# A change to a kernel

A Trainium2 kernel in raw Bass. Each change is traced through the code before it is run; then its result is given, and at the end why.

## The inputs

The reference program's inputs, by name, type and shape:

~~~text
L0_attn_x: float32 [2, 2048, 256]
L0_attn_norm_w: float32 [256]
L0_attn_in_proj_w: float32 [1024, 256]
L0_attn_conv_w: float32 [512, 4]
L0_attn_conv_b: float32 [512]
L0_attn_x_proj_w: float32 [48, 512]
L0_attn_dt_proj_w: float32 [512, 16]
L0_attn_dt_proj_b: float32 [512]
L0_attn_A_log: float32 [512, 16]
L0_attn_D: float32 [512]
L0_attn_out_proj_w: float32 [256, 512]
L0_ffn_w1_w: float32 [1024, 256]
L0_ffn_w1_s: float32 [1024]
L0_ffn_w2_w: float32 [1024, 256]
L0_ffn_w2_s: float32 [1024]
L0_ffn_h1_w: float32 [1024, 1024]
L0_ffn_h1_s: float32 [1024]
L0_ffn_h2_w: float32 [1024, 1024]
L0_ffn_h2_s: float32 [1024]
L0_ffn_w3_w: float32 [256, 1024]
L0_ffn_w3_s: float32 [256]
~~~

## The kernel

This version passes the check below. Parts that the changes do not touch are left out, as marked.

~~~python
from contextlib import ExitStack
import concourse.bass as bass
from concourse import mybir
ALU = mybir.AluOpType
ACT = mybir.ActivationFunctionType
AX = mybir.AxisListType
F32 = mybir.dt.float32
F32R = mybir.dt.float32r
I32 = mybir.dt.int32
P = 128
T = 256
TT = T // P
# ... lines 13 to 15 left out
class Steps:
    def __init__(self, sem, names):
        self.sem, self.names = sem, list(names)
        self.per_chunk = len(self.names)
    def at(self, chunk, name):
        return chunk * self.per_chunk + (2 * self.per_chunk + self.names.index(name) + 1)
    def piece(self, chunk, index):
        return chunk * (16 * self.per_chunk) + index * 16 + (2 * self.per_chunk + 1) * 16
def build(nc, x, in_proj, x_proj, dt_proj, out_proj, w1, w2, h1, h2, w3, cols, w3_s, out):
# ... lines 25 to 29 left out
    DT, KM, HM = DI // P, DM // P, HID // P
# ... lines 31 to 33 left out
    at, col_at = 0, {}
    for name, width in (("conv_w", DT * CONV), ("conv_b", DT), ("dt_b", DT), ("D", DT), ("A_log", DT * N),
                        ("norm_w", KM), ("w1_s", HM), ("w2_s", HM), ("h1_s", HM), ("h2_s", HM)):
# ... lines 37 to 42 left out
    with ctx:
# ... lines 44 to 47 left out
        def sem(name):
            return ctx.enter_context(nc.semaphore(name))
# ... lines 50 to 82 left out
        all_stats = sb("stats", [P, 3, TT, 6])
# ... lines 84 to 91 left out
        S = [sb(f"S{i}", [P, DT, T]) for i in range(3)]
# ... lines 93 to 97 left out
        first_decay = sb("first_decay", [P, N, DT])
        carried = sb("carried", [P, N, DT])
        zeros = sb("zeros", [P, DT])
        xt = sb("xt", [P, TT, DM])
        o = sb("o", [P, TT, DM])
        x1_both = sb("x1", [P, 2, TT, DM])
        x1 = [x1_both[:, i, :, :] for i in range(2)]
        xf_hi = sb("xf_hi", [P, KM, T], F32R)
        Rw = sb("Rw", [P, HM, T])
        Ghi = sb("Ghi", [P, HM, T], F32R)
        Glo = sb("Glo", [P, HM, T], F32R)
        xf_lo = sb("xf_lo", [P, KM, T], F32R)
        xfT_hi, xfT_lo = xf_hi[:, :, :], xf_lo[:, :, :]
        mr = [sb(f"mr{i}", [P, 2, TT]) for i in range(2)]
        tsm = sb("tsm", [P, 12, TT])
        fsm = sb("fsm", [P, 6, TT])
        SC = HID
        w_piece = sb("w_piece", [P, 2 * P])
        STAGES = [(w, src, k) for w, src, n in ((w_1, w1, KM), (w_2, w2, KM), (w_h1, h1, HM), (w_h2, h2, HM))
                  for k in range(n)] + [(w_3, w3, k) for k in range(0, HM, SC // DM)]
        inexact = sb("inexact", [1, 1])
        some_inexact = sb("some_inexact", [1, 1], I32)
        LAYER_PIECES = HM * HM // 2
        TAIL_PIECES = 2 * HM + LAYER_PIECES
        END_PIECES = LAYER_PIECES + TT * HM
        dA = [pb(f"dA{i}", [P, 2, T]) for i in range(2)]
        sT = [pb(f"sT{i}", [P, DI]) for i in range(TT)]
        hP = [pb(f"hP{i}", [P, 2, T]) for i in range(2)]
        fP = [pb(f"fP{i}", [P, 2, T]) for i in range(2)]
        def c_(name, i, n=1):
            return col[:, col_at[name] + i:col_at[name] + i + n]
        B_ORDER = [(i + HM // 4) % (HM // 2) for i in range(HM // 2)]
        ahead_vec = Steps(sem("ahead_vec"), ["x_stats", "x_aggr"])
        head_vec = Steps(sem("head_vec"),
                         ["z0", "z1", "tap0", "tap1", "tap2",
                          "sum", "res", "delta"])
        scan_vec = Steps(sem("scan_vec"),
                         [f"{k}{n}" for n in range(N) for k in ("d01_", "d23_")])
        acc_vec = Steps(sem("acc_vec"), [f"y{t}_{n}" for n in range(N) for t in range(TT)])
# ... lines 137 to 143 stand in the diff
        decay_act = Steps(sem("decay_act"), [f"{k}{n}" for n in range(N) for k in ("e01_", "e23_")])
        carry_act = Steps(sem("carry_act"), [f"h{n}" for n in range(N)])
        tail_act = Steps(sem("tail_act"),
# ... lines 147 to 154 stand in the diff
                        ["yT0", "yT1", "out", "xfT"] + [f"a{i}" for i in range(HM // 2)] + [f"b{i}" for i in B_ORDER]
                        + [f"h1_{m}" for m in range(HM)])
        end_pe = Steps(sem("end_pe"), [f"h2_{m}" for m in range(HM)] + ["w3"])
        head_pool = Steps(sem("head_pool"), ["first_rate", "X"])
        ROOT = ["minus", "w", "h", "g", "s", "sw", "n", "r", "nmr"]
        head_ln = Steps(sem("head_ln"), ["minus", "w1", "v", "w", "h", "g", "s", "sw", "n", "r", "nmr", "mr"])
        tail_ln = Steps(sem("tail_ln"), [f"{s}_{k}" for s in "ox" for k in ROOT])
        end_ln = Steps(sem("end_ln"), ROOT)
        carry_pool = Steps(sem("carry_pool"), ["low", "high"])
        scan_pool = Steps(sem("scan_pool"), [f"{k}{n}" for n in range(N) for k in ("product", "dBu")])
        tail_pool = Steps(sem("tail_pool"), ["x1", "lo0_1", "lo0_0"])
        end_pool = Steps(sem("end_pool"), ["lo1_0", "lo1_1", "lo2_0", "lo2_1", "out", "sum"])
        xh_in = Steps(sem("xh_in"), ["dma"] * 15 + ["landed"])
        xt_in = Steps(sem("xt_in"), ["dma"] * 15 + ["landed"])
        b_stored = Steps(sem("b_stored"), ["dma"] * 15 + ["landed"])
        b_in = [Steps(sem(f"b_in{i}"), range(LOADS // 2)) for i in range(2)]
        out_stored = Steps(sem("out_stored"), ["dma"] * 15 + ["landed"])
        tail_piece_in = Steps(sem("tail_piece_in"), range(TAIL_PIECES))
        tail_piece_used = Steps(sem("tail_piece_used"), range(TAIL_PIECES))
        end_piece_in = Steps(sem("end_piece_in"), range(END_PIECES))
        end_piece_used = Steps(sem("end_piece_used"), range(END_PIECES))
        M = range(HM)
        last_pe = Steps(sem("last_pe"),
                        ["yT0", "yT1", "out0", "out1"] + [f"e2_{m}" for m in M[:7]] + ["xfT", "e2_7", "e3"]
                        + [f"{k}{m}" for m in M for k in "ab"] + [f"f1_{m}" for m in M] + [f"f2_{m}" for m in M]
                        + ["f3_0", "f3_1"])
        last_act = Steps(sem("last_act"),
                         ["o_base", "e1_low", "e1_hi_low", "e1_mid", "e1_hi_mid"]
                         + [f"e1_{k}{m}" for m in (6, 7) for k in "gh"] + ["e2_g0", "e2_h0", "o_norm"]
                         + [f"e2_{k}{m}" for m in (1, 2, 3) for k in "gh"] + ["xf"]
                         + [f"e2_{k}{m}" for m in (4, 5, 6) for k in "gh"] + ["xf_hi", "e2_g7", "e2_h7", "ab_g0"]
                         + [s for m in M[1:] for s in (f"ab_g{m}", f"ab_h{m - 1}")] + ["ab_h7"]
                         + [f"f{i}_{k}{m}" for i in (1, 2) for m in M for k in "gh"])
        last_vec = Steps(sem("last_vec"),
                         ["y_d0", "y_d1", "yz0", "yz1", "e1_lo6", "e1_lo7", "o_add", "o_stats", "o_aggr", "e2_lo0",
                          "x1", "x_stats", "x_aggr"] + [f"e2_lo{m}" for m in range(1, 7)] + ["xf_lo", "e2_lo7", "ab_p0"]
                         + [s for m in M[1:] for s in (f"ab_p{m}", f"ab_lo{m - 1}")]
                         + ["ab_lo7", "e_scaled", "e_stats", "e_aggr", "f1_lo0", "f1_lo1", "e_norm", "e_sum"]
# ... lines 193 to 221 left out
        staging = [Rw[:, i * HM // 2:(i + 1) * HM // 2, :].rearrange("p a b -> p (a b)") for i in range(2)]
# ... lines 223 to 227 left out
        STAGE_BUF = [s % 7 if s < 20 else s - 20 for s in range(S_COUNT)]
        STAGE_USE = [STAGE_BUF[:s].count(STAGE_BUF[s]) for s in range(S_COUNT)]
        ON_POOL = (3, 4, 5, 6, 7)
        ROUND_AT = {0: (12,), 1: (13,), 2: (14,), 3: (15,), 4: (16,), 5: (17,), 6: (18,), 7: (19,), 10: (20,), 15: (21,)}
        MARK_AT = {0: (9,), 1: (10,), 2: (11,), 4: (12,), 5: (13,), 6: (14,), 7: (15,), 8: (16,), 9: (17,), 10: (18,),
                   11: (19,), 12: (20,), 18: (21,)}
        FIRST_BODY = 9
        counts = fP[0][0:1, :, :].rearrange("p a b -> p (a b)")
        def start(eng, *steps):
            for s in steps:
                eng.sem_inc(s.sem, 2 * s.per_chunk)
        def iterate(engine, body):
            body(0, 0, 0, scan=True, head=True)
            body(1, 1, 1, scan=True, head=True, tail=True)
            for c in range(2, CHUNKS - 1):
                body(c, c % 2, c % 3, scan=True, head=True, tail=True, end=True,
                     seq_start=(c % PER_SEQ == 0), head_seq_start=((c + 1) % PER_SEQ == 0))
            body(CHUNKS - 1, 1, (CHUNKS - 1) % 3, scan=True, tail=True, end=True)
        HALVES = 2 * N
        def rows_ahead(c, hs, late):
            return ([c + 1] if c < 2 and hs == 3 else []) + ([c + 2] if 1 <= c < CHUNKS - 2 and hs == late else [])
        def stages_at(c, hs, table):
            return table.get(hs, ()) if isinstance(c, int) and c == 0 else ()
        def slot(third, n):
            return (n + third) % 3
        def slot_before(c, n):
            return (c, n - 3) if n >= 3 else (c - 1, n - 3 + N)
        USES = (["yT0", "yT1", "out"] + [f"h2_{m}" for m in range(2, HM)] + ["xfT", "w3"] + [f"a{i}" for i in range(HM // 2)]
                + [f"b{i}" for i in B_ORDER] + [f"h1_{m}" for m in range(HM)])
        def ring(par, use):
            return fP[(par + USES.index(use)) % 2]
        def last_reader(c, use, tail=True, end=True):
            def reader(c, name):
                if name[:2] == "yT":
                    return tail_vec, c - 1, f"yz{name[2]}"
                if name == "out":
                    return tail_vec, c - 1, "o_add"
                if name == "xfT":
                    return tail_vec, c - 1, "xf_lo"
# ... lines 267 to 273 stand in the diff
            assert len(USES) % 2 == 1
            at = USES.index(use) - 2
            while at >= 0:
                of_end = USES[at] == "w3" or USES[at].startswith("h2")
                if end if of_end else tail:
                    return reader(c, USES[at])
                at -= 2
            return reader(c - 1, USES[at + len(USES)])
        def bank_h2(gp, m):
            return hP[m] if m < 2 else ring(gp, f"h2_{m}")
        LAST = CHUNKS - 1
        def is_last(f):
            return isinstance(f, int) and f == LAST - 1
        LAST_USES = ([f"e2_{m}" for m in M[:7]] + ["xfT", "e2_7"] + [f"{k}{m}" for m in M for k in "ab"]
                     + [f"f1_{m}" for m in M] + [f"f2_{m}" for m in M])
        LAST_BANKS = ([sT[t][:, :].rearrange("p (a b) -> p a b", a=2) for t in range(TT)]
                      + [dA[i][:, :, :] for i in range(2)])
        def last_bank(use):
            return LAST_BANKS[LAST_USES.index(use) % 4]
        def last_free(use):
            i = LAST_USES.index(use) - 4
            if i < 0:
                return (last_vec, "o_add") if i >= -2 else (last_vec, "yz1")
            name = LAST_USES[i]
            if name == "xfT":
                return last_vec, "xf_lo"
            if name[0] == "b":
                return last_vec, f"ab_p{name[1]}"
            if name[0] == "a":
                return last_act, f"ab_g{name[1]}"
            return last_act, f"{name[:3]}h{name[3]}"
        def last_hi(second, k):
            return last_set[2 + k // DT][:, k % DT, :] if second else Ghi[:, k, :]
        def last_lo(second, k):
            return last_set[k // DT][:, k % DT, :] if second else Glo[:, k, :]
        e_out, f_out = e_sp[:, 0:2, :], e_sp[:, 2:4, :]
        block = ctx.enter_context(nc.Block())
        @block.sync
        def _(sp):
# ... lines 313 to 353 left out
            def body(c, par, third, scan=False, head=False, tail=False, end=False, prepare=False,
# ... lines 355 to 370 left out
                if tail:
                    with sp.If(some_lo[0] != 0):
                        if end:
                            for t in range(TT):
                                with sp.Fori(0, HM) as k:
                                    sp.wait_ge(end_piece_used.sem,
                                               end_piece_used.at(c - 2, 0) - 1 + LAYER_PIECES + t * HM + k)
                                    sp.dma_start(w_piece[:, :], w3.rearrange("(k p) n -> k p n", p=P)[k])\
# ... lines 379 to 395 left out
                if end:
                    sp.wait_ge(end_pool.sem, end_pool.at(c - 2, "sum"))
# ... lines 398 to 402 left out
            def stream_end(g):
# ... lines 404 to 408 left out
                for t in range(TT):
                    with sp.Fori(0, HM) as k:
                        sp.wait_ge(end_piece_used.sem, end_piece_used.at(g, 0) - 1 + LAYER_PIECES + t * HM + k)
                        sp.dma_start(w_piece[:, :], w3.rearrange("(k p) n -> k p n", p=P)[k])\
# ... lines 413 to 435 left out
        def _(pool):
            start(pool, last_pool, last_ln, head_ln, tail_ln, end_ln, head_pool, carry_pool, scan_pool, tail_pool, end_pool)
# ... lines 438 to 448 left out
            def root(steps, c, names, w, g, s, r):
# ... lines 450 to 453 left out
                pool.tensor_tensor(r, w, half, ALU.mult).then_inc(steps.sem, 1)
                pool.tensor_tensor(g, w, half, ALU.pow).then_inc(steps.sem, 1)
                pool.wait_ge(steps.sem, steps.at(c, g_))
                pool.tensor_tensor(s, g, g, ALU.mult).then_inc(steps.sem, 1)
                pool.wait_ge(steps.sem, steps.at(c, s_))
                pool.tensor_tensor(s, s, r, ALU.mult).then_inc(steps.sem, 1)
# ... lines 460 to 462 left out
                pool.tensor_tensor(r, s, g, ALU.mult).then_inc(steps.sem, 1)
                pool.wait_ge(steps.sem, steps.at(c, r_))
            def normal(steps, c, mark, mv, sm, row):
                w, g, s, m = (sm[:, i, :] for i in range(row + 2, row + 6))
                names = [mark + k for k in ROOT]
                pool.tensor_tensor(m, mv[:, :, 0], minus_one, ALU.mult).then_inc(steps.sem, 1)
                pool.tensor_tensor(w, mv[:, :, 1], ln_eps, ALU.add).then_inc(steps.sem, 1)
                root(steps, c, names[1:8], w, g, s, sm[:, row, :])
                pool.tensor_tensor(sm[:, row + 1, :], m, sm[:, row, :], ALU.mult).then_inc(steps.sem, 1)
            def front(c, par, third, n):
# ... lines 473 to 482 left out
                pool.tensor_tensor(s[:, :, :], X[par][:, :, :], row[:, None, :].broadcast_to([P, DT, T]),
                                   ALU.mult).then_inc(scan_pool.sem, 1)
                pool.wait_ge(scan_pool.sem, scan_pool.at(c, f"product{n}"))
                pool.tensor_tensor(s[:, :, 0], s[:, :, 0], carried[:, n, :], ALU.add).then_inc(scan_pool.sem, 1)
            def carry_in(c, half, first):
# ... lines 488 to 494 left out
                def decayed():
# ... lines 496 to 498 left out
                    pool.tensor_tensor(carried[:, rows, :], carry[:, rows, :], first_decay[:, rows, :],
                                       ALU.mult).then_inc(carry_pool.sem, 1)
# ... lines 501 to 511 left out
            def head_factors(h):
                    w, g, s, m = hsm[:, 4:6, :], hsm[:, 6:8, :], hsm[:, 8:10, :], hsm[:, 10, :]
                    rows = hsm[:, 0:4, :].rearrange("p (a b) t -> p a b t", b=2)
                    pool.tensor_tensor(m, hmv[:, :, 0], minus_one, ALU.mult).then_inc(head_ln.sem, 1)
                    pool.tensor_tensor(w[:, 0, :], hmv[:, :, 1], ln_eps, ALU.add).then_inc(head_ln.sem, 1)
                    pool.tensor_tensor(w[:, 1, :], hmv[:, :, 1], both_scale, ALU.mult).then_inc(head_ln.sem, 1)
# ... lines 518 to 520 left out
                    pool.tensor_tensor(rows[:, :, 1, :], m[:, None, :].broadcast_to([P, 2, TT]), rows[:, :, 0, :],
                                       ALU.mult).then_inc(head_ln.sem, 1)
            def head_step(h, hp, hs, first):
# ... lines 524 to 529 left out
                if hs == 28:
# ... lines 531 to 533 left out
                    pool.tensor_tensor(first_decay[:, :, :], A[:, :].rearrange("p (d n) -> p n d", n=N),
                                       delta[hp][:, None, :, 0].broadcast_to([P, N, DT]),
                                       ALU.mult).then_inc(head_pool.sem, 1)
                    pool.tensor_tensor(X[hp][:, :, :], delta[hp][:, :, :], uc[hp][:, :, :],
                                       ALU.mult).then_inc(head_pool.sem, 1)
                if hs == 29:
                    carry_in(h, 0, first)
            def low_part(act_steps, c, name, half):
                rows = slice(half * HM // 2, (half + 1) * HM // 2)
                pool.wait_ge(act_steps.sem, act_steps.at(c, name))
                return pool.tensor_tensor(Glo[:, rows, :], Rw[:, rows, :], Ghi[:, rows, :].bitcast(F32), ALU.subtract)
# ... lines 545 to 557 left out
            def end_step(g, gp, hs):
                if hs in (0, 1):
                    low_part(tail_act, g, f"hi1_{hs}", hs).then_inc(end_pool.sem, 1)
                if hs in (12, 13):
                    low_part(end_act, g, f"hi2_{hs - 12}", hs - 12).then_inc(end_pool.sem, 1)
                if hs == 16:
                    pool.wait_ge(end_act.sem, end_act.at(g, "w3"))
                    pool.wait_ge(late_in, 16 * LATE)
                    pool.tensor_tensor(o[:, :, :], o[:, :, :], s_3[:, None, :].broadcast_to([P, TT, DM]),
                                       ALU.mult).then_inc(end_pool.sem, 1)
                if hs == 18:
                    pool.wait_ge(end_vec.sem, end_vec.at(g, "aggr"))
                    normal(end_ln, g, "", fmv, fsm, 0)
                if hs == 23:
                    pool.wait_ge(end_act.sem, end_act.at(g, "norm"))
                    pool.tensor_tensor(x1[gp][:, :, :], x1[gp][:, :, :], o[:, :, :], ALU.add).then_inc(end_pool.sem, 1)
            def body(c, par, third, scan=False, head=False, tail=False, end=False, prepare=False,
                     seq_start=None, head_seq_start=None):
                for hs in range(HALVES):
# ... lines 577 to 583 left out
                    for h in rows_ahead(c, hs, 20):
# ... lines 585 to 610 left out
            for q in range(2):
                wait_first(first_vec, f"X{q}")
                d = slice(2 * q, 2 * q + 2)
                p_ = pool.tensor_tensor(S[0][:, d, :], X[0][:, d, :],
                                        Bs[:, 0, 0, :][:, None, :].broadcast_to([P, 2, T]), ALU.mult)
# ... lines 616 to 622 left out
            for name, rows, dst, free in (("low", slice(0, 4), last_set[0][:, :, :], (tail_vec, "yz1")),
# ... lines 624 to 627 left out
                pool.tensor_tensor(dst, Rw[:, rows, :], hi.bitcast(F32), ALU.subtract).then_inc(last_pool.sem, 1)
# ... lines 629 to 637 left out
        def _(pe):
            start(pe, first_pe, last_pe, head_pe, turn_pe, tail_pe, end_pe, tail_piece_used, end_piece_used)
# ... lines 640 to 686 left out
            def head_step(h, hp, hs):
                if hs == 8:
                    pe.wait_ge(head_act.sem, head_act.at(h, "hn"))
                    pe.wait_ge(head_vec.sem, head_vec.at(h - 1, "delta"))
                    if h >= 3:
                        pe.wait_ge(end_act.sem, end_act.at(h - 3, "h2_1"))
# ... lines 693 to 728 left out
            def keep_warm(f, fp, count):
                steps, chunk, name = last_reader(f + 1, "h1_0")
                pe.wait_ge(steps.sem, steps.at(chunk, name))
                for _ in range(count):
                    pe.matmul(ring(1 - fp, "h1_0")[:, 0, 0:P], ident[:, :], ident[:, :], start=True, stop=True)
            def branch(f, fp, which, i, stream):
# ... lines 735 to 739 left out
                for t in range(2):
                    m = 2 * i + t
                    mm = split_products(ring(1 - fp, name)[:, t, :], (w_1, w_2)[which], slice(m * P, (m + 1) * P),
# ... lines 743 to 745 left out
            def hidden1_first(f, fp):
# ... lines 747 to 749 left out
                for k in range(HM // 2, HM):
                    for half in (Ghi, Glo):
                        pe.matmul(ring(1 - fp, "h1_0")[:, 0, :], w_h1[:, k, 0:P], half[:, k, :],
                                  start=(k == HM // 2 and half is Ghi), stop=False)
            def hidden1_second(f, fp):
                pe.wait_ge(tail_pool.sem, tail_pool.at(f, "lo0_0"))
                for k in range(HM // 2):
                    for half in (Ghi, Glo):
                        mm = pe.matmul(ring(1 - fp, "h1_0")[:, 0, :], w_h1[:, k, 0:P], half[:, k, :],
                                       start=False, stop=(k == HM // 2 - 1 and half is Glo))
                mm.then_inc(tail_pe.sem, 1)
            def hidden1(f, fp, m, stream):
# ... lines 762 to 771 left out
                split_products(ring(1 - fp, f"h1_{m}")[:, 0, :], w_h1, slice(m * P, (m + 1) * P), Ghi, Glo,
                               [(k + HM // 2) % HM for k in range(HM)],
                               tail_piece_used, tail_piece_in, f, piece if stream else None, second).then_inc(tail_pe.sem, 1)
            def hidden2(g, gp, m, stream, tail):
                second = None
                if m == 0:
                    pe.wait_ge(end_pool.sem, end_pool.at(g, "lo1_0"))
                    second = end_pool.sem, end_pool.at(g, "lo1_1")
                if m < 2:
                    pe.wait_ge(head_vec.sem, head_vec.at(g + 2, "delta"))
                else:
                    steps, chunk, name = last_reader(g + 2, f"h2_{m}", tail=tail)
                    pe.wait_ge(steps.sem, steps.at(chunk, name))
                split_products(bank_h2(gp, m)[:, 0, :], w_h2, slice(m * P, (m + 1) * P), Ghi, Glo, range(HM),
                               end_piece_used, end_piece_in, g, m * (HM // 2) if stream else None, second)\
                    .then_inc(end_pe.sem, 1)
# ... lines 788 to 794 left out
            def hidden2_low(g, m):
                pe.wait_ge(end_pool.sem, end_pool.at(g, "lo1_0"))
                for k in range(HM // 2):
                    pe.matmul(hP[m][:, 0, :], w_h2[:, k, m * P:(m + 1) * P], Glo[:, k, :], start=False, stop=False)
            def hidden2_second(g, m):
                pe.wait_ge(end_pool.sem, end_pool.at(g, "lo1_1"))
# ... lines 801 to 804 left out
                mm.then_inc(end_pe.sem, 1)
            def last_product(g, gp, stream, tail):
                steps, chunk, name = last_reader(g + 2, "w3", tail=tail)
                pe.wait_ge(steps.sem, steps.at(chunk, name))
                bank = ring(gp, "w3")
                toks = [slice(t * P, (t + 1) * P) for t in range(TT)]
                if stream:
                    pe.wait_ge(end_pool.sem, end_pool.at(g, "lo2_1"))
# ... lines 813 to 820 left out
                    pe.nop().then_inc(end_pe.sem, 1)
                    return
                for t in range(TT):
                    for half in range(2):
                        pe.wait_ge(end_act.sem, end_act.at(g, f"hi2_{half}"))
                        for k in range(half * HM // 2, (half + 1) * HM // 2):
                            pe.matmul(bank[:, t, :], Ghi[:, k, toks[t]], w_3[:, k, :], start=(k == 0), stop=False)
                    for half in range(2):
                        pe.wait_ge(end_pool.sem, end_pool.at(g, f"lo2_{half}"))
# ... lines 830 to 832 left out
                mm.then_inc(end_pe.sem, 1)
            def tail_step(f, fp, hs):
                if hs == 2:
                    for i in range(2):
                        steps, chunk, name = last_reader(f + 1, f"yT{i}")
                        pe.wait_ge(steps.sem, steps.at(chunk, name))
                        for t in range(TT):
                            pe.wait_ge(acc_vec.sem, acc_vec.at(f, f"y{t}_{N - 1}"))
                            for d in range(2):
                                mm = pe.transpose(ring(1 - fp, f"yT{i}")[:, d, t * P:(t + 1) * P],
                                                  acc[:, t, (2 * i + d) * P:(2 * i + d + 1) * P], ident[:, :])
                        mm.then_inc(tail_pe.sem, 1)
                if hs == 3:
# ... lines 846 to 848 left out
                    for t in range(TT):
                        mm = products(ring(1 - fp, "out")[:, t, :], lambda k: z[fp][:, k, t * P:(t + 1) * P],
                                      lambda k: w_out[:, k, :], DT)
                    mm.then_inc(tail_pe.sem, 1)
                if hs == 12:
# ... lines 854 to 856 left out
                    for k in range(KM):
                        for t in range(TT):
                            mm = pe.transpose(ring(1 - fp, "xfT")[:, k, t * P:(t + 1) * P],
# ... lines 860 to 883 left out
            def end_step(g, gp, hs, tail):
                if hs == 4:
                    with pe.If(some_lo[0] != 0):
                        for m in range(2):
                            hidden2(g, gp, m, True, tail)
# ... lines 889 to 891 left out
                if 5 <= hs < 11:
                    with pe.If(some_lo[0] != 0):
                        hidden2(g, gp, hs - 3, True, tail)
                    with pe.Else():
                        hidden2(g, gp, hs - 3, False, tail)
                if hs == 15:
                    with pe.If(some_lo[0] != 0):
                        last_product(g, gp, True, tail)
                    with pe.Else():
                        last_product(g, gp, False, tail)
# ... lines 902 to 1095 left out
        def _(act):
            start(act, first_act, last_act, head_act, decay_act, carry_act, tail_act, end_act, b_stored, b_in[0], b_in[1])
# ... lines 1098 to 1101 left out
            act.activation(A[:, :], c_("A_log", 0, DT * N), ACT.Exp).then_inc(A_made, 1)
# ... lines 1103 to 1170 left out
            def head_step(h, hp, hs, first):
# ... lines 1172 to 1174 left out
                if hs == 9:
                    act.wait_ge(head_pe.sem, head_pe.at(h, "hT"))
                    for k in range(KM):
                        a = act.activation(hT[:, k, :], hP[0][:, k, :], ACT.Copy, scale=c_("norm_w", k))
# ... lines 1179 to 1185 left out
                if hs == 14:
                    act.wait_ge(head_act.sem, head_act.at(h, "u1"))
                    for d in range(DT):
                        u = hP[(d // 2 + 1) % 2][:, d % 2, :]
                        a = act.activation(u, u, ACT.Identity,
                                           scale=c_("conv_w", d * CONV + CONV - 1), bias=c_("conv_b", d))
# ... lines 1192 to 1226 left out
            def silus(h, hp, f, fp, head, tail):
                if tail:
                    act.wait_ge(tail_act.sem, tail_act.at(f, f"a{HM - 1}"))
                    for i in (1, 0):
                        half = slice(i * HM // 2, (i + 1) * HM // 2)
                        act.activation(Rw[:, half, :], Rw[:, half, :], ACT.Silu).then_inc(tail_act.sem, 1)
# ... lines 1233 to 1241 left out
            def tail_step(f, fp, hs):
                if hs == 2:
                    act.wait_ge(xt_in.sem, xt_in.at(f, "landed"))
                    act.wait_ge(end_pool.sem, end_pool.at(f - 2, "sum"))
# ... lines 1246 to 1252 left out
                if hs == 14:
                    act.wait_ge(tail_pe.sem, tail_pe.at(f, "xfT"))
                    act.copy(xfT_hi, ring(1 - fp, "xfT")[:, :, :]).then_inc(tail_act.sem, 1)
                if hs in (16, 17):
                    if hs == 16:
                        act.wait_ge(end_pool.sem, end_pool.at(f - 1, "lo2_1"))
                    for i in (2 * hs - 32, 2 * hs - 31):
                        act.wait_ge(tail_pe.sem, tail_pe.at(f, f"a{i}"))
                        for t in range(2):
                            m = 2 * i + t
                            act.activation(Rw[:, m, :], ring(1 - fp, f"a{i}")[:, t, :], ACT.Copy,
                                           scale=c_("w1_s", m)).then_inc(tail_act.sem, 1)
                if hs in (19, 22):
                    half = 1 if hs == 19 else 0
                    rows = slice(half * HM // 2, (half + 1) * HM // 2)
                    if hs == 19:
                        act.wait_ge(end_pe.sem, end_pe.at(f - 1, "w3"))
                    act.wait_ge(tail_vec.sem, tail_vec.at(f, f"b{(half + 1) * HM // 2 - 1}"))
                    act.copy(Ghi[:, rows, :], Rw[:, rows, :]).then_inc(tail_act.sem, 1)
                if 25 <= hs < (31 if is_last(f) else 32):
                    m = hs - 25
                    if m == 0:
                        act.wait_ge(tail_pool.sem, tail_pool.at(f, "lo0_0"))
                    scaled(f, tail_act, tail_pe, f"h1_{m}", m, ring(1 - fp, f"h1_{m}"), c_("h1_s", m))
                if hs == 31 and not is_last(f):
                    m = HM - 1
                    gelu(f, tail_act, f"h1_{HM // 2 - 1}", 0)
                    scaled(f, tail_act, tail_pe, f"h1_{m}", m, ring(1 - fp, f"h1_{m}"), c_("h1_s", m))
                    round_half(f, tail_act, "gelu1_0", 0)
                    gelu(f, tail_act, f"h1_{m}", 1)
                    act.preload_act_table_set(LN_EXP)
            def scaled(c, steps, products, name, m, bank, scale):
                act.wait_ge(products.sem, products.at(c, name))
                act.activation(Rw[:, m, :], bank[:, 0, :], ACT.Copy, scale=scale).then_inc(steps.sem, 1)
            def gelu(c, steps, done, half):
                rows = slice(half * HM // 2, (half + 1) * HM // 2)
                act.wait_ge(steps.sem, steps.at(c, done))
                act.activation(Rw[:, rows, :], Rw[:, rows, :], ACT.Gelu).then_inc(steps.sem, 1)
            def round_half(c, steps, done, half):
                rows = slice(half * HM // 2, (half + 1) * HM // 2)
                act.wait_ge(steps.sem, steps.at(c, done))
                act.copy(Ghi[:, rows, :], Rw[:, rows, :]).then_inc(steps.sem, 1)
            def end_step(g, gp, hs):
                if hs == 0:
# ... lines 1297 to 1312 stand in the diff
                    act.copy(o[:, :, :], ring(gp, "w3")[:, :, :]).then_inc(end_act.sem, 1)
                if hs == 19:
                    act.wait_ge(end_ln.sem, end_ln.at(g, "nmr"))
                    normed(o, o, fsm, 0).then_inc(end_act.sem, 1)
            def body(c, par, third, scan=False, head=False, tail=False, end=False, prepare=False,
                     seq_start=None, head_seq_start=None):
                for hs in range(HALVES):
                    n = hs // 2
                    if head and hs == 24:
                        head_step(c + 1, 1 - par, hs, prepare if head_seq_start is None else head_seq_start)
                    if scan and hs % 2 == 0 and n > 0:
                        keep(c, third, n - 1)
                    if tail and hs == 0:
                        keep(c - 1, (third + 2) % 3, N - 1)
                    if scan and n + 1 < N:
                        front(c, par, n + 1, hs % 2)
                    if head and hs >= HALVES - 2:
                        front(c + 1, 1 - par, 0, hs % 2)
                    if tail and hs == 19:
                        tail_step(c - 1, 1 - par, hs)
                    if end:
                        end_step(c - 2, par, hs)
                    if tail and hs not in (19, 22):
                        tail_step(c - 1, 1 - par, hs)
                    if head and hs != 24:
                        head_step(c + 1, 1 - par, hs, prepare if head_seq_start is None else head_seq_start)
                    if tail and hs == 22:
                        tail_step(c - 1, 1 - par, hs)
                    if scan and hs % 4 == 1 and hs < 24:
                        load_B(c, par, 2 + hs // 4)
                    if hs == 18:
                        silus(c + 1, 1 - par, c - 1, 1 - par, head, tail)
                    for s in stages_at(c, hs, ROUND_AT):
                        round_stage(s)
            def wait_first(steps, name):
                act.wait_ge(steps.sem, steps.at(0, name))
            act.wait_ge(ident_made, 3)
            act.copy(ones_r[:, :], ones[:, :]).then_inc(ones_rounded, 1)
# ... lines 1351 to 1357 left out
            for k in range(KM):
                a = act.activation(hT[:, k, :], hP[0][:, k, :], ACT.Copy, scale=c_("norm_w", k))
# ... lines 1360 to 1362 left out
            for q in range(2):
# ... lines 1364 to 1366 left out
                for i in range(2):
                    d = 2 * q + i
                    a = act.activation(hP[1 - q][:, i, :], hP[1 - q][:, i, :], ACT.Identity,
                                       scale=c_("conv_w", d * CONV + CONV - 1), bias=c_("conv_b", d))
# ... lines 1371 to 1384 left out
            for q in range(2):
                wait_first(first_pe, f"d{q}")
                for i in range(2):
                    d = 2 * q + i
                    act.activation(delta[0][:, d, :], hP[q][:, i, :], ACT.Relu, bias=c_("dt_b", d))
                    a = act.activation(hP[q][:, i, :], hP[q][:, i, :], ACT.Abs, bias=c_("dt_b", d))
# ... lines 1391 to 1412 left out
            def gelu_tile(done, layer, m, bank, scale, second):
                act.wait_ge(*done)
                act.activation(Rw[:, m, :], bank, ACT.Gelu, scale=scale).then_inc(last_act.sem, 1)
                act.activation(last_hi(second, m), bank, ACT.Gelu, scale=scale).then_inc(last_act.sem, 1)
            def e2(m):
# ... lines 1418 to 1421 left out
                gelu_tile((last_pe.sem, last_pe.at(0, f"e2_{m}")), "e2", m, last_bank(f"e2_{m}")[:, 0, :],
                          c_("h2_s", m), False)
            act.preload_act_table_set("gelu_and_others")
            act.wait_ge(xt_in.sem, xt_in.at(LAST, "landed"))
            act.wait_ge(end_pool.sem, end_pool.at(LAST - 2, "sum"))
            normed(o, xt, mr[1], 0).then_inc(last_act.sem, 1)
            act.wait_ge(scan_pool.sem, scan_pool.at(LAST - 1, f"dBu{N - 1}"))
            for name, a, b, dst in (("low", 0, 4, last_set[2][:, :, :]), ("mid", 4, 6, last_set[3][:, 0:2, :])):
                act.wait_ge(tail_act.sem, tail_act.at(LAST - 1, f"h1_{b - 1}"))
                act.activation(Rw[:, a:b, :], Rw[:, a:b, :], ACT.Gelu).then_inc(last_act.sem, 1)
                wait_last(last_act, f"e1_{name}")
                act.copy(dst, Rw[:, a:b, :]).then_inc(last_act.sem, 1)
            for m in (6, 7):
                gelu_tile((tail_pe.sem, tail_pe.at(LAST - 1, f"h1_{m}")), "e1", m, ring(1, f"h1_{m}")[:, 0, :],
                          c_("h1_s", m), True)
# ... lines 1437 to 1450 left out
            for m in range(HM + 1):
                if m < HM:
                    wait_last(last_pe, f"a{m}")
                    act.activation(Rw[:, m, :], last_bank(f"a{m}")[:, 0, :], ACT.Silu,
                                   scale=c_("w1_s", m)).then_inc(last_act.sem, 1)
                if m > 0:
                    wait_last(last_vec, f"ab_p{m - 1}")
                    act.copy(last_hi(True, m - 1), Rw[:, m - 1, :]).then_inc(last_act.sem, 1)
            act.preload_act_table_set("gelu_and_others")
            for i, scale in ((1, "h1_s"), (2, "h2_s")):
                wait_last(last_vec, "ab_lo7" if i == 1 else "f1_lo7")
                for m in range(HM):
                    gelu_tile((last_pe.sem, last_pe.at(0, f"f{i}_{m}")), f"f{i}", m,
                              last_bank(f"f{i}_{m}")[:, 0, :], c_(scale, m), i == 2)
        @block.vector
        def _(dve):
            start(dve, ahead_vec, first_vec, last_vec, head_vec, scan_vec, acc_vec, tail_vec, end_vec)
# ... lines 1468 to 1480 left out
            def stats(steps, c, names, src, stat, mv):
# ... lines 1482 to 1489 left out
            def back(c, third, n, half):
# ... lines 1491 to 1495 left out
                a = dve.tensor_tensor_scan(pair, dA[half][:, :, :].rearrange("p d t -> p (d t)"), pair, 0.0,
                                           ALU.mult, ALU.add)
                a.then_inc(scan_vec.sem, 1)
            def gather(c, par, n, t):
                dve.wait_ge(turn_pe.sem, turn_pe.at(c, f"t{t}_{n}"))
                y, w = acc[:, t, :], CT[par][:, t, n:n + 1]
                if n == 0:
                    dve.wait_ge(head_act.sem, head_act.at(c, "ct"))
                    dve.wait_ge(tail_pe.sem, tail_pe.at(c - 1, "yT1"))
                    a = dve.tensor_scalar(y, sT[t][:, :], w, None, ALU.mult)
                else:
                    dve.wait_ge(acc_vec.sem, acc_vec.at(c, f"y{t}_{n - 1}"))
                    a = dve.scalar_tensor_tensor(y, sT[t][:, :], w, y, ALU.mult, ALU.add)
                a.then_inc(acc_vec.sem, 1)
            def head_step(h, hp, hs):
                if hs in (12, 13):
# ... lines 1512 to 1517 left out
                    dve.tensor_scalar(z[hp][:, 2 * q:2 * q + 2, :], hP[(q + 1) % 2][:, :, :], 1.0, None,
                                      ALU.mult).then_inc(head_vec.sem, 1)
                if hs in (16, 17, 18):
# ... lines 1521 to 1525 left out
                    for d in range(DT):
                        u = hP[(d // 2 + 1) % 2][:, d % 2, :]
                        a = dve.scalar_tensor_tensor(u, u_ext[:, d, k:k + T], c_("conv_w", d * CONV + k), u,
                                                     ALU.mult, ALU.add)
# ... lines 1530 to 1543 left out
                if hs == 27:
                    dve.wait_ge(head_act.sem, head_act.at(h, "l"))
                    for q in range(2):
                        d = slice(2 * q, 2 * q + 2)
                        a = dve.tensor_tensor(delta[hp][:, d, :], hP[q][:, :, :], X[hp][:, d, :], ALU.subtract)
                    a.then_inc(head_vec.sem, 1)
            def split_input(f, fp):
                dve.wait_ge(tail_act.sem, tail_act.at(f, "xf_hi"))
                dve.tensor_tensor(xfT_lo, ring(1 - fp, "xfT")[:, :, :], xfT_hi.bitcast(F32),
                                  ALU.subtract).then_inc(tail_vec.sem, 1)
            def tail_step(f, fp, hs, head):
                if hs == 1:
                    for i in range(2):
                        dve.wait_ge(tail_pe.sem, tail_pe.at(f, f"yT{i}"))
                        for d in (2 * i, 2 * i + 1):
                            y = ring(1 - fp, f"yT{i}")[:, d % 2, :]
                            a = dve.scalar_tensor_tensor(y, uc[fp][:, d, :], c_("D", d), y, ALU.mult, ALU.add)
                        a.then_inc(tail_vec.sem, 1)
                    for i in range(2):
                        dve.wait_ge(tail_vec.sem, tail_vec.at(f, f"y_d{i}"))
                        dve.tensor_tensor(z[fp][:, 2 * i:2 * i + 2, :], ring(1 - fp, f"yT{i}")[:, :, :],
                                          z[fp][:, 2 * i:2 * i + 2, :], ALU.mult).then_inc(tail_vec.sem, 1)
                if hs == 4:
                    dve.wait_ge(tail_act.sem, tail_act.at(f, "o_base"))
                    dve.wait_ge(tail_pe.sem, tail_pe.at(f, "out"))
                    dve.tensor_tensor(o[:, :, :], ring(1 - fp, "out")[:, :, :], o[:, :, :],
                                      ALU.add).then_inc(tail_vec.sem, 1)
                    dve.wait_ge(tail_vec.sem, tail_vec.at(f, "o_add"))
                    stats(tail_vec, f, ("o_stats", "o_aggr"), o, tstat, tmv)
                if hs == 8:
                    dve.wait_ge(tail_pool.sem, tail_pool.at(f, "x1"))
                    stats(tail_vec, f, ("x_stats", "x_aggr"), x1[fp], tstat, tmv)
                if hs in (19, 20, 21):
                    for i in {19: B_ORDER[:2], 20: B_ORDER[2:3], 21: B_ORDER[3:]}[hs]:
                        dve.wait_ge(tail_act.sem, tail_act.at(f, f"silu{2 * i // (HM // 2)}"))
                        dve.wait_ge(tail_pe.sem, tail_pe.at(f, f"b{i}"))
                        for t in range(2):
                            m = 2 * i + t
# ... lines 1582 to 1587 stand in the diff
            def body(c, par, third, scan=False, head=False, tail=False, end=False, prepare=False,
                     seq_start=None, head_seq_start=None):
                for hs in range(HALVES):
                    n = hs // 2
                    if scan:
                        back(c, third, n, hs % 2)
                    if hs % 2 == 0:
                        if scan and n >= 2:
                            gather(c, par, n - 2, 1)
                        if tail and n == 0:
                            gather(c - 1, 1 - par, N - 2, 1)
                    else:
                        if scan and n >= 1:
                            gather(c, par, n - 1, 0)
# ... lines 1602 to 1608 stand in the diff
                        split_input(c - 1, 1 - par)
                    if end:
                        end_step(c - 2, par, hs)
                    if tail:
                        tail_step(c - 1, 1 - par, hs, head)
                    if head:
                        head_step(c + 1, 1 - par, hs)
                    for s in stages_at(c, hs, MARK_AT):
                        mark_stage(s)
                    if isinstance(c, int) and c == 0 and hs == HALVES - 1:
                        dve.wait_ge(stage_counted, len(STAGES))
                        dve.tensor_reduce(inexact[:, 0:1], counts, AX.X, ALU.add).then_inc(flag_set, 1)
                        dve.wait_ge(flag_set, 1)
                        dve.tensor_scalar(some_inexact[:, :], inexact[:, 0:1], 0.0, None,
                                          ALU.is_gt).then_inc(flag_set, 1)
            def wait_first(steps, name):
                dve.wait_ge(steps.sem, steps.at(0, name))
            dve.wait_ge(xh_in.sem, xh_in.at(0, "landed"))
            stats(first_vec, 0, ("x_stats", "x_aggr"), xh, hstat, hmv)
            for s in range(3):
                mark_stage(s)
            for q in range(2):
                for k in range(CONV - 1):
                    if k == 0:
                        wait_first(first_act, f"base{q}")
                    else:
                        wait_first(first_vec, f"tap{q}_{k - 1}")
                    for i in range(2):
                        d = 2 * q + i
                        u = hP[1 - q][:, i, :]
                        a = dve.scalar_tensor_tensor(u, u_ext[:, d, k:k + T], c_("conv_w", d * CONV + k), u,
                                                     ALU.mult, ALU.add)
                    a.then_inc(first_vec.sem, 1)
            for s in range(3, 7):
                mark_stage(s)
            for q in range(2):
                pair = slice(2 * q, 2 * q + 2)
                wait_first(first_act, f"e{q}")
# ... lines 1647 to 1651 left out
            for q in range(2):
# ... lines 1653 to 1657 left out
                dve.tensor_tensor(X[0][:, pair, :], delta[0][:, pair, :], uc[0][:, pair, :],
                                  ALU.mult).then_inc(first_vec.sem, 1)
# ... lines 1660 to 1667 left out
            def low_tile(layer, m, second):
                wait_last(last_act, f"{layer}_h{m}")
                dve.tensor_tensor(last_lo(second, m), Rw[:, m, :], last_hi(second, m).bitcast(F32),
                                  ALU.subtract).then_inc(last_vec.sem, 1)
            def scaled_out(dst, banks, name):
                for t in range(TT):
                    wait_last(last_pe, name[t])
                    a = dve.tensor_tensor(dst[:, t, :], banks[t], s_3[:, :], ALU.mult)
# ... lines 1676 to 1679 left out
            for i in range(2):
                wait_last(last_pe, f"yT{i}")
                for d in (2 * i, 2 * i + 1):
                    y = hP[i][:, d % 2, :]
                    a = dve.scalar_tensor_tensor(y, uc[1][:, d, :], c_("D", d), y, ALU.mult, ALU.add)
                a.then_inc(last_vec.sem, 1)
            for i in range(2):
                wait_last(last_vec, f"y_d{i}")
                dve.tensor_tensor(z[1][:, 2 * i:2 * i + 2, :], hP[i][:, :, :], z[1][:, 2 * i:2 * i + 2, :],
                                  ALU.mult).then_inc(last_vec.sem, 1)
# ... lines 1690 to 1697 left out
            stats(last_vec, 0, ("o_stats", "o_aggr"), o, tstat, tmv)
# ... lines 1699 to 1703 left out
            stats(last_vec, 0, ("x_stats", "x_aggr"), x1[1], tstat, tmv)
# ... lines 1705 to 1711 left out
            for m in range(HM + 1):
                if m < HM:
                    wait_last(last_act, f"ab_g{m}")
                    wait_last(last_pe, f"b{m}")
                    dve.scalar_tensor_tensor(Rw[:, m, :], last_bank(f"b{m}")[:, 0, :], c_("w2_s", m), Rw[:, m, :],
                                             ALU.mult, ALU.mult).then_inc(last_vec.sem, 1)
# ... lines 1718 to 1722 left out
            stats(last_vec, 0, ("e_stats", "e_aggr"), e_out, fstat, fmv)
# ... lines 1724 to 1726 left out
            for t in range(TT):
                a = dve.tensor_scalar(e_out[:, t, :], e_out[:, t, :], fsm[:, 0, t:t + 1], fsm[:, 1, t:t + 1],
                                      ALU.mult, ALU.add)
# ... lines 1730 to 1738 left out
            stats(last_vec, 0, ("f_stats", "f_aggr"), f_out, hstat, hmv)
            wait_last(last_ln, "f_nmr")
            for t in range(TT):
                dve.tensor_scalar(f_out[:, t, :], f_out[:, t, :], hsm[:, 0, t:t + 1], hsm[:, 1, t:t + 1],
                                  ALU.mult, ALU.add).then_inc(last_vec.sem, 1)
                wait_last(last_vec, f"f_norm{t}")
                dve.tensor_tensor(x1[1][:, t, :], x1[1][:, t, :], f_out[:, t, :], ALU.add).then_inc(last_vec.sem, 1)
def kernel(**inputs):
# ... lines 1747 to 1755 left out
    arrays = {
# ... lines 1757 to 1760 left out
        "h1": a[F + "h1_w"].T, "h2": a[F + "h2_w"].T, "w3": a[F + "w3_w"].T,
        "cols": _np.concatenate([tiles(a[k]) for k in (
            A + "conv_w", A + "conv_b", A + "dt_proj_b", A + "D", A + "A_log", A + "norm_w",
            F + "w1_s", F + "w2_s", F + "h1_s", F + "h2_s")], axis=1),
# ... lines 1765 to 1774 left out
~~~

## The check

Each version is built for the chip and then run in the instruction-level simulator with its race detector on. The run must end, and the outputs must be finite and agree with the reference within bounds. A version can fail by a data race, a semaphore race, a deadlock, NaN or inf, wrong values, a read of memory that it has not written, or a refusal by the build. The simulator fills memory that was never written with NaN and refuses most reads of bytes that still belong to an earlier tile.

## Change 1, to the kernel above

~~~diff
--- before.py
+++ after.py
@@ -137,7 +137,7 @@
         tail_vec = Steps(sem("tail_vec"),
                          ["y_d0", "y_d1", "yz0", "yz1", "o_add", "o_stats", "o_aggr", "x_stats", "x_aggr", "xf_lo"] + [f"b{m}" for i in B_ORDER for m in (2 * i, 2 * i + 1)])
         end_vec = Steps(sem("end_vec"),
-                        ["stats", "aggr"])
+                        ["h2_6", "h2_7", "stats", "aggr"])
         head_act = Steps(sem("head_act"),
                          ["hn", "hT", "halo", "u0", "u1", "cbase", "silu0", "silu1",
                           "zs", "dtx", "ct", "v0", "v1", "e", "l", "first_decay"])
@@ -147,8 +147,8 @@
                          ["o_base", "o_norm", "xf", "xf_hi"] + [f"a{m}" for m in range(HM)]
                          + ["silu1", "silu0", "hi0_1", "hi0_0"] + [f"h1_{m}" for m in range(HM - 1)]
                          + ["gelu1_0", f"h1_{HM - 1}", "hi1_0", "gelu1_1", "hi1_1"])
-        end_act = Steps(sem("end_act"), [f"h2_{m}" for m in range(HM - 1)]
-                        + ["gelu2_0", f"h2_{HM - 1}", "hi2_0", "gelu2_1", "hi2_1", "w3", "norm"])
+        end_act = Steps(sem("end_act"), [f"h2_{m}" for m in range(HM - 2)]
+                        + ["gelu2_0", "hi2_0", "gelu2_1", "hi2_1", "w3", "norm"])
         head_pe = Steps(sem("head_pe"), ["hT", "z0", "z1", "u0", "u1", "xp", "cT", "d0", "d1"])
         turn_pe = Steps(sem("turn_pe"), [f"t{t}_{n}" for n in range(N) for t in range(TT)])
         tail_pe = Steps(sem("tail_pe"),
@@ -267,7 +267,7 @@
                 if name == "w3":
                     return end_act, c - 2, "w3"
                 if name.startswith("h2"):
-                    return end_act, c - 2, name
+                    return end_vec if name in ("h2_6", "h2_7") else end_act, c - 2, name
                 if name.startswith("h1"):
                     return tail_act, c - 1, name
                 return (tail_act if name[0] == "a" else tail_vec), c - 1, f"{name[0]}{2 * int(name[1:]) + 1}"
@@ -1297,16 +1297,17 @@
                     round_half(g, tail_act, "gelu1_1", 1)
                 if hs == 12:
                     round_half(g, end_act, "gelu2_1", 1)
-                if 4 <= hs < 12:
+                if 4 <= hs < 10:
                     m = hs - 4
                     if m == 0:
                         act.wait_ge(end_pool.sem, end_pool.at(g, "lo1_1"))
-                    if m == HM - 1:
-                        gelu(g, end_act, f"h2_{HM // 2 - 1}", 0)
                     scaled(g, end_act, end_pe, f"h2_{m}", m, bank_h2(gp, m), c_("h2_s", m))
                 if hs == 11:
+                    gelu(g, end_act, f"h2_{HM // 2 - 1}", 0)
+                    act.wait_ge(end_pe.sem, end_pe.at(g, "h2_7"))
                     round_half(g, end_act, "gelu2_0", 0)
-                    gelu(g, end_act, f"h2_{HM - 1}", 1)
+                    act.wait_ge(end_vec.sem, end_vec.at(g, "h2_7"))
+                    gelu(g, end_act, f"h2_{HM - 3}", 1)
                     act.preload_act_table_set(LN_EXP)
                 if hs == 16:
                     act.wait_ge(end_pe.sem, end_pe.at(g, "w3"))
@@ -1582,6 +1583,13 @@
                             dve.scalar_tensor_tensor(Rw[:, m, :], ring(1 - fp, f"b{i}")[:, t, :], c_("w2_s", m),
                                                      Rw[:, m, :], ALU.mult, ALU.mult).then_inc(tail_vec.sem, 1)
             def end_step(g, gp, hs):
+                if hs in (11, 12):
+                    m = hs - 5
+                    if m == 6:
+                        dve.wait_ge(end_pool.sem, end_pool.at(g, "lo1_1"))
+                    dve.wait_ge(end_pe.sem, end_pe.at(g, f"h2_{m}"))
+                    dve.tensor_scalar(Rw[:, m, :], ring(gp, f"h2_{m}")[:, 0, :], c_("h2_s", m), None,
+                                      ALU.mult).then_inc(end_vec.sem, 1)
                 if hs == 18:
                     dve.wait_ge(end_pool.sem, end_pool.at(g, "out"))
                     stats(end_vec, g, ("stats", "aggr"), o, fstat, fmv)
@@ -1602,7 +1610,7 @@
                         if tail and n == 0:
                             gather(c - 1, 1 - par, N - 1, 0)
                             gather(c - 1, 1 - par, N - 1, 1)
-                    for h in rows_ahead(c, hs, 13):
+                    for h in rows_ahead(c, hs, 11):
                         dve.wait_ge(xh_in.sem, xh_in.at(h, "landed"))
                         stats(ahead_vec, h, ("x_stats", "x_aggr"), xh, hstat, hmv)
                     if tail and hs == 15:
~~~

### Trace

1. Diff in order.
- `end_vec` goes from 2 to 4 names per chunk: h2_6, h2_7, stats, aggr.
- `end_act` loses h2_6 and h2_7. It becomes h2_0..h2_5, gelu2_0, hi2_0, gelu2_1, hi2_1, w3, norm (12 names).
- `reader` in `last_reader` sends h2_6/h2_7 to `end_vec`. This touches PE waits on the ring banks `fP[0]`, `fP[1]`.
- ACT `end_step`: `scaled` now runs at hs 4..9 only. The first Gelu moves to hs 11, with explicit waits on `end_pe` h2_7 and `end_vec` h2_7. The second Gelu waits for h2_5.
- DVE `end_step`: new `tensor_scalar` at hs 11 and 12, from the ring bank to `Rw[:, 6]` and `Rw[:, 7]`.
- DVE `rows_ahead` late point moves from 13 to 11: `xh`, `hstat`, `hmv`.

2. Counts on `end_act`. Issue order is hs 4..9: h2_0..h2_5; hs 11: gelu2_0, hi2_0, gelu2_1; hs 12: hi2_1; hs 16: w3; hs 19: norm. That is 12 increments in list order. For g=0, the start of 24 plus index 5 plus 1 gives h2_5 = 30; gelu2_0 = 31, hi2_0 = 32. For g=1 everything is 12 higher. The last end chunk repeats the pattern.

3. Counts on `end_vec`. The start adds 8. For g=0, h2_6 = 9 at hs 11, h2_7 = 10 at hs 12, and stats = 11 and aggr = 12 at hs 18. Pool waits on "aggr" by name. Increments come from one in-order engine, so a wait for 10 cannot be met by anything else. Does a printed line still ask `end_act` for h2_6 or h2_7? The printed users include `last_reader`, the PE head's "h2_1", and Pool's hi2_/w3/norm names. None does; left-out lines cannot be checked.

4. PSUM ring. USES has 27 entries: h2_2..h2_7 at 3..8, xfT at 9, w3 at 10. With gp=0, h2_6 uses `fP[1]` and h2_7 uses `fP[0]`. Each bank is 2*256*4 = 2048 bytes, one full bank.
- Before h2_6 PE waits for h2_4 (ACT, hs 8); before h2_7 it waits for h2_5 (ACT, hs 9).
- xfT is the next use of h2_6's bank: index 9-2 = 7, so the reader is now `end_vec, c - 2, "h2_6"`. With c=f+1 this is the DVE read at hs 11 of the same body.
- w3: index 8, `end_vec` h2_7.
- a0: index 9, xfT's reader, unchanged.
For c=1 the search still names h2_6, of chunk -1, and the start of 8 already meets that wait. While DVE reads h2_6's bank PE may write h2_7's, which is the other bank. Collision is by bank and quadrant, and each later writer waits on the true reader, so nothing meets there.

5. Operand legality. DVE reads fp32 `ring(gp, ...)[:, 0, :]` [128,256] from PSUM, one tensor input, with a [P,1] scalar from SBUF, and writes fp32 SBUF. The Trainium skill's PSUM page permits one PSUM tensor input for VectorE. The scalar `c_("h2_s", m)` comes from `col`, as `c_("w2_s", m)` does for DVE; the load itself is left out. `end_pe` h2_6 also stands behind earlier ACT products scaled from `col`.

6. Does DVE overwrite `Rw` rows 6 and 7 too early? Their previous reader is Pool's `low_part(tail_act, g, "hi1_1", 1)`, which increments lo1_1. DVE has `dve.wait_ge(end_pool.sem, end_pool.at(g, "lo1_1"))` before m=6, and m=7 follows it in the same stream. Pool's lo1_1 itself waited for hi1_1, hence for the last ACT write and read of those rows. ACT concurrently writes rows 0..5, which are disjoint.

7. Reads of those rows. The second Gelu covers rows 4..7. It waits for `end_vec` h2_7, which covers row 6 as well since DVE completes in FIFO order and both increments are counted, and for `end_act` h2_5, covering rows 4 and 5. The first Gelu waits for h2_3. `round_half` waits for each Gelu.

8. The removed h2_7 `scaled` also protected `Ghi`. `gelu2_0` rounding overwrites `Ghi` rows 0..3, which h2_7's matmuls read. The added `act.wait_ge(end_pe.sem, end_pe.at(g, "h2_7"))` stands before `round_half(g, end_act, "gelu2_0", 0)`. Pool's write of `Glo` waits for hi2_0, so it is behind h2_7 too. hi2_1 at hs 12 is later still.

9. Is there a wait cycle? ACT at hs 11 now blocks until DVE reaches its hs 12 end step. DVE needs, before that:
- `back` for n=6, half 0: decay e01_6, which ACT issues in `front(c, par, n + 1, hs % 2)` at hs 10, before the block;
- dBu6 from Pool. Pool at hs 12 may wait for hi2_0, but ACT issues that before its `end_vec` wait, so Pool passes hs 12;
- `gather(c, par, 4, 1)`: turn_pe t1_4, which depends on d23_4 (DVE hs 9) and the release of `sT[1]` by y1_3 (DVE hs 10);
- end_pe h2_7 at PE hs 10, whose bank wait is h2_5 at ACT hs 9.
None of the printed edges returns to ACT after hs 11.

10. One corner remains: PE at hs 12 transposes xfT, probably behind ACT's "xf", and the hs of "xf" is left out. If t1_4 were issued after xfT, and "xf" stood behind ACT's `end_vec` wait at hs 11, a cycle DVE hs 12, PE hs 12, ACT hs 11 would close. The PE body order is left out. DVE consumes t0_4 at hs 11 and t1_4 at hs 12, so an issue behind the hs 12 tail would be very late. This stays open but unsupported.

11. The xfT wait on h2_6 needs only DVE hs 11. DVE's h2_6 needs PE hs 9, and h2_7 needs PE hs 10. DVE's own head steps at 12 and 13 follow its `end_step`, so z0 is postponed until h2_7. h2_7 precedes PE's hs 12 in the queue and does not wait for z0 in any printed line.

12. Statistics moved to hs 11. For c=1, h=3; for a middle c, h=c+2; the last trip is c=CHUNKS-3. DVE still waits for `xh_in` landed. Is `hmv` still being read by Pool for h=c+1? ACT's "hn" of c+1 uses those factors, and PE already waits for "hn" at hs 8, so ACT issues it by then. The `xh` load has to follow "hn"; the SP line for that is left out, yet no DVE operand changed, only its place. For c=1, h=2 is done at hs 3 and h=3 at hs 11, with "hn" of 2 between them. Its source dependencies at hs 8 or lower do not need DVE hs 11.
The `ahead_vec` order x_stats, x_aggr per chunk is unchanged, and Pool's consumer at hs 20 is still later. New neighbours on DVE at hs 11 are the h=c+2 statistics and then the h2_6 product, on separate buffers.

13. Branch at the end. `LAST_BANKS` uses `sT` and `dA`, not the ring, and `last_free` never names h2_6. For g=LAST-2 the ordinary body runs on all engines with end=True, so both new products exist there. The next writer of `Rw` in the tail waits for lo2_1, which is behind hi2_1.

14. Weighing. The riskiest new access is DVE's write of `Rw[:, 6:8]` from the ring banks. It is closed by the lo1_1 wait, by the `end_pe` waits, and on the far side by `act.wait_ge(end_vec.sem, end_vec.at(g, "h2_7"))` and the edited `reader`. The `Ghi` overwrite is closed by the explicit h2_7 wait. The residual risk is a cycle through left-out PE or SP order around hs 11 and 12. The forecast is a pass.

Verdict before the run: it passes the check (chance of passing: 83 in 100).

### Result

The version passed the check.

## Why change 1 passed

A near version failed with a data race:

~~~text
RaceCondition: Single-core race (core 0)
WRITE(Ghi) without proper synchronization with prior op READ(Ghi) which is PE instruction #801, but this WRITE is only synchronized with PE instructions through #780.
Prior Instruction I-7449 :  PE Matmult wait:S[end_act]>=30 out=[dt.float32@fP0_set:[[512, 128], [1, 256]]] in=[dt.float32r@Ghi_set:[[2048, 128], [1, 256]], dt.float32r@w_h2_set+896:[[8192, 128], [1, 128]]] start_tensor_calc=True stop_tensor_calc=False tile_size=(128, 128) tile_position=(0, 0) 
Current Instruction I-27222 : ACT TensorCopy wait:S[end_act]>=31 out=[dt.float32r@Ghi_set:[[2048, 128], [1, 1024]]] in=[dt.float32@Rw_set:[[2048, 128], [1, 1024]]]  update:S[end_act]++1
~~~

From that version to this one:

~~~diff
--- before.py
+++ after.py
@@ -1305,4 +1305,5 @@
                 if hs == 11:
                     gelu(g, end_act, f"h2_{HM // 2 - 1}", 0)
+                    act.wait_ge(end_pe.sem, end_pe.at(g, "h2_7"))
                     round_half(g, end_act, "gelu2_0", 0)
                     act.wait_ge(end_vec.sem, end_vec.at(g, "h2_7"))
~~~

The easiest place to break is the ACT rounding into `Ghi` at hs 11. `round_half(g, end_act, "gelu2_0", 0)` writes `Ghi` rows 0 to 3, while the PE product h2_7 reads all of `Ghi`. In the passing kernel, `scaled` for m = 7 ran before it in the ACT stream and waited on `end_pe` for h2_7. The change moves that scaling to DVE, so ACT's last product wait from `scaled` is for h2_5.

The near version shows the gap. The PE Matmult I-7449 reads `Ghi_set` with weights at `w_h2_set+896`, column 7 * 128, so it belongs to h2_7. It starts after `end_act` 30, which is h2_5. The ACT copy I-27222 waits only for `end_act` 31, which is gelu2_0. Neither wait orders the copy after the read, and the message says the copy is synchronized with PE only through #780, while the read is #801.

The differing line, `act.wait_ge(end_pe.sem, end_pe.at(g, "h2_7"))`, sits before the copy and supplies the edge. The later `end_vec` wait for h2_7 comes after the copy, so it cannot. The deciding rule, that a write must be ordered after another engine's earlier read, comes from the code and the message; the overview skill page says engines synchronise only through semaphores.

The trace in hindsight. The forecast was right. Step 8 decided it: the removed `scaled` also protected `Ghi`, and the new `end_pe` wait replaces it. One slip stands in step 1: "The first Gelu moves to hs 11". It was already there, since m = HM - 1 = 7 gave hs = 11; only the scaling of m = 6 and 7 left ACT. The recounted values 30 and 31 on `end_act`, 9 to 12 on `end_vec`, and the 27 ring uses hold. Step 10 rested on the left-out position of "xf" and the left-out PE body order, and step 12 on the left-out SP lines. The pass settles the cycle doubt for the simulated run only; a chip was not run.

To carry over. When a scaling step moves from one engine to another, list every wait the moved step performed and check which later writes on the old engine relied on it, here the overwrite of the matmul's own input `Ghi`.
